# A change to a kernel

A Trainium2 kernel in raw Bass. Each change is traced through the code before it is run; then its result is given, and at the end why.

## The reference

~~~python
import numpy as np
import jax
import jax.numpy as jnp
def _softmax(x, axis=-1):
    return jax.nn.softmax(x, axis=axis)
def _gelu(x):
    return jax.nn.gelu(x, approximate=True)
def _silu(x):
    return jax.nn.silu(x)
def _sigmoid(x):
    return jax.nn.sigmoid(x)
def _layernorm(x, axis=-1, eps=1e-05):
    m = jnp.mean(x, axis=axis, keepdims=True)
    v = jnp.var(x, axis=axis, keepdims=True)
    return (x - m) / jnp.sqrt(v + eps)
def _scatter_add(tgt, idx, src, axis=0):
    return tgt.at[idx].add(src)
def _segment_sum(src, seg, n):
    return jax.ops.segment_sum(src, seg, n)
kernel_name = 'mk_rec_standalone_d1_rec_r8_17ae1a'
def setup_inputs(seed: int=0):
    np.random.seed(seed)
    _w = jnp.asarray
    def _rec_inputs():
        import jax
        import jax.numpy as jnp
        _rk = jax.random.key(seed)
        r_x = -0.000104943 + 0.999951 * jax.random.normal(jax.random.fold_in(_rk, 1), (1024, 24, 1024), jnp.float32)
        return r_x
    r_x = _rec_inputs()
    def _L0_rec_setup():
        import jax, jax.numpy as jnp
        import numpy as np
        B = 1024
        T = 24
        S = 1024
        key = jax.random.key(seed)
        k1, k2, k3, k4, k5 = jax.random.split(key, 5)
        x = jax.random.normal(k1, (B, T, S), dtype=jnp.float32)
        W1 = jax.random.normal(k2, (S, T), dtype=jnp.float32) * (1.0 / np.sqrt(T))
        b1 = jax.random.normal(k3, (S,), dtype=jnp.float32) * 0.01
        W2 = jax.random.normal(k4, (S, S), dtype=jnp.float32) * (1.0 / np.sqrt(S))
        b2 = jax.random.normal(k5, (S,), dtype=jnp.float32) * 0.01
        return {'x': x, 'W1': W1, 'b1': b1, 'W2': W2, 'b2': b2}
    _L0_rec_all = _L0_rec_setup()
    _L0_rec_in = {k: v for k, v in _L0_rec_all.items() if k in ('W1', 'b1', 'W2', 'b2')}
    del _L0_rec_all
    return {'r_x': r_x, 'L0_rec_W1': _L0_rec_in['W1'], 'L0_rec_b1': _L0_rec_in['b1'], 'L0_rec_W2': _L0_rec_in['W2'], 'L0_rec_b2': _L0_rec_in['b2']}
def reference(r_x, L0_rec_W1, L0_rec_b1, L0_rec_W2, L0_rec_b2):
    import jax
    import jax.numpy as jnp
    def _L0_rec_ref(x, W1, b1, W2, b2):
        import jax, jax.numpy as jnp
        import numpy as np
        B = 1024
        T = 24
        S = 1024
        h = jax.nn.sigmoid(jnp.einsum('bts,st->bs', x, W1) + b1)
        return h @ W2.T + b2
    y = _L0_rec_ref(r_x, L0_rec_W1, L0_rec_b1, L0_rec_W2, L0_rec_b2)
    return y
_drawn_inputs = setup_inputs
def setup_inputs(seed=0):
    import zlib
    import numpy as np
    out = dict(_drawn_inputs(seed))
    spreads = {}
    factors = {'L0_rec_b1': 8.0, 'L0_rec_b2': 3.149}
    for name, (base, spread) in spreads.items():
        noise = np.random.default_rng([zlib.crc32(name.encode()), seed]).standard_normal(out[name].shape)
        drawn = base * np.exp(spread * noise) if base else spread * noise
        out[name] = jnp.asarray(drawn.astype(out[name].dtype))
    for name, factor in factors.items():
        out[name] = (out[name] * factor).astype(out[name].dtype)
    return out
~~~

## The kernel

This version passes the check below.

~~~python
from contextlib import ExitStack
import concourse.bass as bass
from concourse import mybir
F32 = mybir.dt.float32
F32R = mybir.dt.float32r
ALU = mybir.AluOpType
ACT = mybir.ActivationFunctionType
P = 128
BANK = 512
STAGES = (
    (0, 0, 4, 0, (2, 3, 5, 7, 9, 11, 13, 15, 17, 18), "keep"),
    (0, 4, 6, 0, (0, 2, 3, 5, 6, 8, 9, 11, 12, 14, 15, 17), "last"),
    (4, 0, 6, 6, (0, 2, 3, 5, 6, 8, 9, 11, 12, 14, 18, 20, 21, 23), "keep"),
    (4, 4, 6, 10, (1, 3, 4, 6, 7, 9, 11, 13), "last"),
)
CUT = 2
NC = 4
def rec_kernel(nc, x, W1, b1, W2, b2, out):
    B, T, S = x.shape
    O = W2.shape[0]
    JT = BANK // P
    SC = S // P
    OH = O // BANK
    NS = len(STAGES)
    LAST = NS - 1
    RING = 5
    NATS = 6
    XBANKS = 6
    REST = 12
    assert (B, T, S, O) == (2 * BANK, 24, 1024, 1024)
    pools = [s[2] for s in STAGES]
    splits = [s[3] for s in STAGES]
    fate = [s[5] for s in STAGES]
    NK0, NK = pools[0], max(pools)
    HALF = JT // 2
    halves = [[(0, CUT), (CUT, JT - CUT)] if r else [(0, JT)] for r in splits]
    loads = [[(t, 0, JT) for t in range(pools[i], T - splits[i])] for i in range(NS)]
    for i in range(NS):
        loads[i] += [(t, *half) for half in halves[i] for t in range(T - splits[i], T) if splits[i]]
    units = []
    for i in range(NS):
        order = []
        for t, row, n in loads[i]:
            if t == T - 2:
                order += [("n", 0, c, row, n) for c in range(NC)]
            order += [("x", t, c, row, n) for c in range(NC)]
        units.append(order)
    first_unit = [sum(len(o) for o in units[:i]) for i in range(NS)]
    UNITS = sum(len(o) for o in units)
    sums = [[(c, *half) for half in halves[i] for c in range(NC)] for i in range(NS)]
    sums[LAST] = [(c, 0, CUT) for c in range(NC)] + [(c, j, 1) for j in range(CUT, JT) for c in range(NC)]
    first_sum = [sum(len(o) for o in sums[:i]) for i in range(NS)]
    TAIL = NC
    OUTS = OH * JT
    kept_at = [OUTS * sum(f == "keep" for f in fate[:i]) for i in range(NS)]
    added_at = [OUTS * sum(f != "keep" for f in fate[:i]) for i in range(NS)]
    SUBS = JT // min(CUT, JT - CUT)
    held, use_end, signals = {}, [], {}
    for i in range(NS):
        for v, (t, row, n) in enumerate(loads[i]):
            if v and n < JT and loads[i][v - 1][2] == n and held[i, loads[i][v - 1][0], loads[i][v - 1][1]][1] + 2 <= JT // n:
                sub = held[i, loads[i][v - 1][0], loads[i][v - 1][1]][1] + 1
            else:
                use_end.append(0)
                sub = 0
            use = len(use_end) - 1
            signals[use % RING, sub] = signals.get((use % RING, sub), 0) + 16
            held[i, t, row] = (use, sub, signals[use % RING, sub])
            use_end[use] = first_unit[i] + units[i].index(("x", t, NC - 1, row, n))
    parts = [(i, k, f) for i in range(NS) for k in range(pools[i]) for f in range(2)]
    first_part = [2 * sum(pools[:i]) for i in range(NS)]
    def sum_turned(i, f):
        return first_unit[i] + max(v for v, u in enumerate(units[i])
                                   if u[0] == "n" and u[3] < (f + 1) * HALF and u[3] + u[4] > f * HALF) + 1
    def sums_made(m):
        return m + 1 - 2 * (parts[m][0] + 1)
    def sum_end(i, p):
        c, row, n = sums[i][p]
        return first_unit[i] + max(v for v, u in enumerate(units[i]) if u[2] == c and u[3] <= row < u[3] + u[4]) + 1
    def sum_of(i, c, j):
        return max(p for p, (sc, row, n) in enumerate(sums[i]) if sc == c and row <= j < row + n)
    def unit_before(i, v):
        c, row, n = units[i][v][2:]
        same = [w for w in range(v) if units[i][w][2] == c and units[i][w][3] < row + n and units[i][w][3] + units[i][w][4] > row]
        return same[-1] if same else None
    x_v = x.rearrange("(j p) t s -> p j t s", p=P)
    out_v = out.rearrange("(j p) o -> p j o", p=P)
    w2_v = W2.rearrange("(h j p) s -> h p j s", p=P, j=JT)
    with ExitStack() as ctx:
        def sb(name, shape, dt=F32):
            return ctx.enter_context(nc.sbuf_tensor(name, shape, dt))
        def sem(name):
            return ctx.enter_context(nc.semaphore(name))
        ring = sb("ring", [P, RING, JT, BANK])
        nat = sb("nat", [P, NATS, HALF, BANK])
        w_hi = sb("w_hi", [P, SC, O], F32R)
        w_lo = sb("w_lo", [P, SC, O], F32R)
        y = sb("y", [P, JT, O])
        acc = sb("acc", [P, NC, BANK])
        h = sb("h", [P, NC, BANK])
        h_hi = sb("h_hi", [P, NC, BANK], F32R)
        h_lo = sb("h_lo", [P, NC, BANK], F32R)
        w1all = sb("w1all", [P, NK, S])
        b2x = sb("b2x", [P, O], F32R)
        ones = sb("ones", [P, P], F32R)
        w1 = sb("w1", [P, SC * T])
        b1row = sb("b1row", [SC, P])
        b1col = sb("b1col", [P, SC])
        ident = sb("ident", [P, P])
        xbank = [ctx.enter_context(nc.psum_tensor(f"xbank{n}", [P, BANK], F32)) for n in range(XBANKS)]
        pbank = [ctx.enter_context(nc.psum_tensor(f"pbank{n}", [P, BANK], F32)) for n in range(2)]
        x_loaded = [[sem(f"x_loaded{n}_{k}") for k in range(SUBS)] for n in range(RING)]
        nat_loaded = [sem(f"nat_loaded{n}") for n in range(NATS)]
        w2_loaded = [sem(f"w2_loaded{n}") for n in range(OH)]
        w1_loaded = sem("w1_loaded")
        b1_loaded = sem("b1_loaded")
        b2_loaded = sem("b2_loaded")
        b2_zeroed = sem("b2_zeroed")
        b2_rounded = sem("b2_rounded")
        b2_ready = sem("b2_ready")
        ones_ready = sem("ones_ready")
        ident_zeroed = sem("ident_zeroed")
        ident_ready = sem("ident_ready")
        set_turned = sem("set_turned")
        set_kept = sem("set_kept")
        w2_turned = sem("w2_turned")
        w_hi_ready = sem("w_hi_ready")
        w_lo_ready = sem("w_lo_ready")
        unit_turned = sem("unit_turned")
        unit_added = sem("unit_added")
        nat_weighed = sem("nat_weighed")
        nat_added = sem("nat_added")
        h_ready = sem("h_ready")
        h_hi_ready = sem("h_hi_ready")
        h_lo_ready = sem("h_lo_ready")
        tail_hi = sem("tail_hi")
        tail_lo = sem("tail_lo")
        out_summed = sem("out_summed")
        part_kept = sem("part_kept")
        y_added = sem("y_added")
        group_stored = [sem(f"group_stored{n}") for n in range(2)]
        stored = sem("stored")
        block = ctx.enter_context(nc.Block())
        def out_half(n):
            j, oh = divmod(n, OH)
            return j, slice(oh * BANK, (oh + 1) * BANK)
        def steps_of(i):
            return 3 * NC + (fate[i] == "keep")
        def part_end(i):
            return first_unit[i] + max(v for v, u in enumerate(units[i]) if u[3] == 0) + 1
        AHEAD = 16
        LATE = 8
        HEAD = OH * CUT * steps_of(LAST)
        STRETCHES = (
            (OUTS * steps_of(0), first_unit[1] + 2 * NC, first_unit[1] + len(units[1]) * 4 // 5),
            (OUTS * steps_of(1), first_unit[2] + 2 * NC, part_end(2) + NC),
            (AHEAD, part_end(2) + 2 * NC, first_unit[3]),
            (OUTS * steps_of(2) - AHEAD - LATE, first_unit[3], part_end(3)),
            (LATE, part_end(3), part_end(3) + 2 * NC),
            (HEAD - REST, part_end(3) + 2 * NC, UNITS),
        )
        tiles_to = [0]
        for order in units:
            for unit in order:
                tiles_to.append(tiles_to[-1] + unit[4])
        def steps_due(u):
            due = 0
            for steps, a, b in STRETCHES:
                if u >= a:
                    due += -(-steps * (tiles_to[min(u + 1, b)] - tiles_to[a]) // (tiles_to[b] - tiles_to[a]))
            return due
        def steps_to(outs):
            return sum(steps_of(g // OUTS) for g in range(outs))
        def out_end(g):
            i, n = divmod(g, OUTS)
            if any(n == OH * row for row, _ in halves[i]):
                return steps_to(g + 1) + 2 * NC + (fate[i] == "keep")
            return steps_to(g + 1)
        def outs_due(u):
            return sum(out_end(g) <= steps_due(u) for g in range((NS - 1) * OUTS + OH * CUT))
        EARLY, SETN = 1 + NK0, 1 + 2 * NK
        SETS = {4 + q: q for q in range(EARLY)}
        SETS.update({38 + 2 * q: EARLY + q for q in range(SETN - EARLY)})
        ROWS = [(0, k) for k in range(NK0)] + [(1, k) for k in range(NK)] + [(0, k) for k in range(NK0, NK)]
        W2S = {14 + 3 * m if m < SC else 58 + 3 * (m - SC): m for m in range(OH * SC)}
        @block.sync
        def _(sp):
            sp.dma_start(w1[:, :].rearrange("p (c t) -> p c t", t=T),
                         W1.rearrange("(c p) t -> p c t", p=P)).then_inc(w1_loaded, 16)
            m = 0
            for i, (j0, c0, _, _, places, _) in enumerate(STAGES):
                for at, (t, row, n) in enumerate(loads[i]):
                    if at in places:
                        s, k, f = parts[m]
                        if m >= NATS and parts[m - NATS][1] < pools[parts[m - NATS][0]] - 1:
                            sp.wait_ge(nat_added, sums_made(m - NATS + 2))
                        elif m >= NATS:
                            sp.wait_ge(unit_turned, sum_turned(parts[m - NATS][0], parts[m - NATS][2]))
                        sj, sc = STAGES[s][0] + HALF * f, STAGES[s][1]
                        sp.dma_start(nat[:, m % NATS, :, :],
                                     x_v[:, sj:sj + HALF, k, sc * P:(sc + NC) * P]).then_inc(nat_loaded[m % NATS], 16)
                        m += 1
                    use, sub, _ = held[i, t, row]
                    if use >= RING and sub == 0:
                        sp.wait_ge(unit_turned, use_end[use - RING] + 1)
                    sp.dma_start(ring[:, use % RING, sub * n:(sub + 1) * n, :],
                                 x_v[:, j0 + row:j0 + row + n, t, c0 * P:(c0 + NC) * P]).then_inc(x_loaded[use % RING][sub], 16)
                    if i == 0 and at == 1:
                        sp.dma_start(y[:, :, :], w2_v[0]).then_inc(w2_loaded[0], 16)
                    if i == 0 and at == 13:
                        sp.wait_ge(w2_turned, SC)
                        sp.dma_start(y[:, :, :], w2_v[1]).then_inc(w2_loaded[1], 16)
            for n in range(OUTS):
                j, cols = out_half(n)
                sp.wait_ge(y_added, added_at[LAST] + n + 1)
                sp.dma_start(out_v[:, JT + j, cols], y[:, j, cols]).then_inc(stored, 16)
            sp.wait_ge(stored, 16 * OUTS)
            sp.wait_ge(group_stored[0], 32)
            sp.wait_ge(group_stored[1], 32)
        @block.tensor
        def _(pe):
            def turn_unit(i, v):
                u = first_unit[i] + v
                kind, t, c, row, n = units[i][v]
                if u >= XBANKS:
                    pe.wait_ge(unit_added, u + 1 - XBANKS)
                end = first_part[i] + 2 * pools[i]
                if kind == "x":
                    use, sub, value = held[i, t, row]
                    if c == 0:
                        pe.wait_ge(x_loaded[use % RING][sub], value)
                elif c == 0:
                    pe.wait_ge(nat_added, sums_made(end - 2 + (row + n - 1) // HALF))
                for a in range(n):
                    if kind == "x":
                        tile = ring[:, use % RING, sub * n + a, c * P:(c + 1) * P]
                    else:
                        tile = nat[:, (end - 2 + (row + a) // HALF) % NATS, (row + a) % HALF, c * P:(c + 1) * P]
                    mm = pe.transpose(xbank[u % XBANKS][:, a * P:(a + 1) * P], tile, ident[:, :])
                mm.then_inc(unit_turned, 1)
            def turn_set(q):
                if q == EARLY:
                    pe.wait_ge(w_lo_ready, SC)
                elif q >= 2:
                    pe.wait_ge(set_kept, q - 1)
                if q == 0:
                    pe.wait_ge(b1_loaded, 16)
                    pe.transpose(pbank[0][:, 0:SC], b1row[:, :], ident[0:SC, 0:SC]).then_inc(set_turned, 1)
                    return
                if q == 1:
                    pe.wait_ge(w1_loaded, 16)
                half, k = ROWS[q - 1]
                for a in range(4):
                    row = w1[:, bass.ds((half * 4 + a) * T + k, 1)].to_broadcast([P, P])
                    mm = pe.transpose(pbank[q % 2][:, a * P:(a + 1) * P], row, ident[:, :])
                mm.then_inc(set_turned, 1)
            def turn_w2(m):
                n, c = divmod(m, SC)
                if c == 0:
                    pe.wait_ge(w2_loaded[n], 16)
                    pe.wait_ge(set_kept, (EARLY, SETN)[n])
                if m >= 2:
                    pe.wait_ge(w_lo_ready, m - 1)
                for j in range(JT):
                    mm = pe.transpose(pbank[m % 2][:, j * P:(j + 1) * P], y[:, j, c * P:(c + 1) * P], ident[:, :])
                mm.then_inc(w2_turned, 1)
            def product_step(step):
                i = max(s for s in range(NS) if steps_to(OUTS * s) <= step)
                per, bias = steps_of(i), int(fate[i] == "keep")
                half = max(r for r, (row, _) in enumerate(halves[i]) if steps_to(OUTS * i) + OH * row * per <= step)
                row = halves[i][half][0]
                k = step - steps_to(OUTS * i) - OH * row * per
                high = 2 * NC + bias
                n, r = divmod(k, per)
                if k < 2 * high:
                    n, r = divmod(k, high)
                elif k < 2 * per:
                    n, r = (k - 2 * high) // NC, high + (k - 2 * high) % NC
                first = n == 0
                n += OH * row
                j, cols = out_half(n)
                if r == 0:
                    if i == 0 and n == 0:
                        pe.wait_ge(w_lo_ready, OH * SC)
                        pe.wait_ge(b2_ready, 1)
                        pe.wait_ge(ones_ready, 1)
                    back, at = divmod(OUTS * i + n - 2, OUTS)
                    if back >= 0 and fate[back] == "keep":
                        pe.wait_ge(part_kept, kept_at[back] + at + 1)
                    if back >= 0 and fate[back] != "keep":
                        pe.wait_ge(y_added, added_at[back] + at + 1)
                rows = slice(j * P, (j + 1) * P)
                if r < bias:
                    pe.matmul(pbank[n % 2][:, :], ones[:, :], b2x[:, cols], start=True, stop=False)
                    return
                if r < high:
                    c, a, w = (r - bias) // 2, h_hi, (w_hi, w_lo)[(r - bias) % 2]
                    if first:
                        pe.wait_ge(h_hi_ready, first_sum[i] + sum_of(i, c, j) + 1)
                else:
                    c, a, w = r - high, h_lo, w_hi
                    if first:
                        pe.wait_ge(h_lo_ready, first_sum[i] + sum_of(i, c, j) + 1)
                mm = pe.matmul(pbank[n % 2][:, :], a[:, c, rows], w[:, STAGES[i][1] + c, cols],
                               start=r == 0, stop=r == per - 1)
                if r == per - 1:
                    mm.then_inc(out_summed, 1)
            pe.wait_ge(ident_ready, 1)
            for i in range(NS):
                for v in range(len(units[i])):
                    turn_unit(i, v)
                    if i == 0 and v in SETS:
                        turn_set(SETS[v])
                    if i == 0 and v in W2S:
                        turn_w2(W2S[v])
                    for step in range(steps_due(first_unit[i] + v - 1), steps_due(first_unit[i] + v)):
                        product_step(step)
            for step in range(steps_due(UNITS - 1), steps_to(OUTS * LAST + OH * CUT)):
                product_step(step)
            for n in range(OH * CUT, OUTS):
                j, cols = out_half(n)
                bank = xbank[(UNITS + n - OH * CUT) % XBANKS]
                pe.wait_ge(unit_added, UNITS - XBANKS + n - OH * CUT + 1)
                for c in range(NC):
                    if n % OH == 0:
                        pe.wait_ge(tail_lo, sum_of(LAST, c, j) - TAIL + 1)
                    for k, (a, w) in enumerate(((h_hi, w_hi), (h_hi, w_lo), (h_lo, w_hi))):
                        mm = pe.matmul(bank[:, :], a[:, c, j * P:(j + 1) * P], w[:, STAGES[LAST][1] + c, cols],
                                       start=c == 0 and k == 0, stop=c == NC - 1 and k == 2)
                mm.then_inc(out_summed, 1)
        @block.vector
        def _(dve):
            def add_unit(i, v):
                u = first_unit[i] + v
                kind, t, c, row, n = units[i][v]
                bank, total = xbank[u % XBANKS][:, :n * P], acc[:, c, row * P:(row + n) * P]
                weight = w1[:, bass.ds((STAGES[i][1] + c) * T + t, 1)]
                dve.wait_ge(unit_turned, u + 1)
                before = unit_before(i, v)
                if before is None:
                    if i > 0:
                        dve.wait_ge(h_ready, first_sum[i - 1] + sum_of(i - 1, c, JT - 1) + 1)
                    nc.vector.tensor_scalar(total, bank, weight, None, ALU.mult).then_inc(unit_added, 1)
                    return
                dve.wait_ge(unit_added, first_unit[i] + before + 1)
                if kind == "n":
                    nc.vector.tensor_tensor(total, bank, total, ALU.add).then_inc(unit_added, 1)
                else:
                    nc.vector.scalar_tensor_tensor(out=total, in0=bank, scalar=weight, in1=total,
                                                   op0=ALU.mult, op1=ALU.add).then_inc(unit_added, 1)
            def split_w2(m):
                n, c = divmod(m, SC)
                cols = slice(n * BANK, (n + 1) * BANK)
                dve.wait_ge(w_hi_ready, m + 1)
                nc.vector.tensor_tensor(w_lo[:, c, cols], pbank[m % 2][:, :], w_hi[:, c, cols].bitcast(F32),
                                        ALU.subtract).then_inc(w_lo_ready, 1)
            def low_part(i, p):
                c, row, n = sums[i][p]
                rows = slice(row * P, (row + n) * P)
                dve.wait_ge(h_hi_ready, first_sum[i] + p + 1)
                nc.vector.tensor_tensor(h_lo[:, c, rows], h[:, c, rows], h_hi[:, c, rows].bitcast(F32),
                                        ALU.subtract).then_inc(h_lo_ready, 1)
            lows = {}
            for i in range(NS):
                if splits[i]:
                    lows.update({part_end(i) + NC + 2 * c: (i, c) for c in range(NC)})
                if i < LAST:
                    lows.update({first_unit[i + 1] + NC + 2 * c: (i, len(sums[i]) - NC + c) for c in range(NC)})
            def add_out(i, n, bank):
                j, cols = out_half(n)
                dve.wait_ge(out_summed, OUTS * i + n + 1)
                dve.wait_ge(part_kept, kept_at[i - 1] + n + 1)
                nc.vector.tensor_tensor(y[:, j, cols], bank[:, :], y[:, j, cols], ALU.add).then_inc(y_added, 1)
            dve.wait_ge(w1_loaded, 16)
            for i in range(NS):
                for v in range(len(units[i])):
                    u = first_unit[i] + v
                    add_unit(i, v)
                    if i == 0 and v - 2 in W2S:
                        split_w2(W2S[v - 2])
                    if u in lows:
                        low_part(*lows[u])
                    for g in range(outs_due(u - 2), outs_due(u - 1)):
                        if fate[g // OUTS] != "keep":
                            add_out(g // OUTS, g % OUTS, pbank[g % 2])
            for p in range(TAIL, len(sums[LAST])):
                c, j, _ = sums[LAST][p]
                rows = slice(j * P, (j + 1) * P)
                dve.wait_ge(h_ready, first_sum[LAST] + p + 1)
                nc.vector.tensor_copy(h_hi[:, c, rows], h[:, c, rows]).then_inc(tail_hi, 1)
                dve.wait_ge(tail_hi, p - TAIL + 1)
                nc.vector.tensor_tensor(h_lo[:, c, rows], h[:, c, rows], h_hi[:, c, rows].bitcast(F32),
                                        ALU.subtract).then_inc(tail_lo, 1)
            for g in range(outs_due(UNITS - 2), OUTS * LAST + OH * CUT):
                add_out(LAST, g - OUTS * LAST, pbank[g % 2])
            for n in range(OH * CUT, OUTS):
                add_out(LAST, n, xbank[(UNITS + n - OH * CUT) % XBANKS])
        @block.scalar
        def _(act):
            act.dma_start(b1row[:, :], b1.rearrange("(c p) -> c p", p=P)).then_inc(b1_loaded, 16)
            for p in (0, 32):
                act.dma_start(h[p:p + 1, 0:OH, :], b2.rearrange("(a h n) -> a h n", a=1, n=BANK)).then_inc(b2_loaded, 16)
            def keep_set(q):
                act.wait_ge(set_turned, q + 1)
                if q == 0:
                    nc.scalar.copy(b1col[:, :], pbank[0][:, 0:SC]).then_inc(set_kept, 1)
                    return
                half, k = ROWS[q - 1]
                nc.scalar.copy(w1all[:, k, half * BANK:(half + 1) * BANK], pbank[q % 2][:, :]).then_inc(set_kept, 1)
            def high_w2(m):
                n, c = divmod(m, SC)
                act.wait_ge(w2_turned, m + 1)
                nc.scalar.copy(w_hi[:, c, n * BANK:(n + 1) * BANK], pbank[m % 2][:, :]).then_inc(w_hi_ready, 1)
            act.wait_ge(b2_loaded, 32)
            act.wait_ge(b2_zeroed, 1)
            for p in (0, 32):
                nc.scalar.copy(b2x[p:p + 1, :].rearrange("a (h n) -> a h n", n=BANK),
                               h[p:p + 1, 0:OH, :]).then_inc(b2_rounded, 1)
            for q in range(EARLY):
                keep_set(q)
            for m in range(SC):
                high_w2(m)
            for q in range(EARLY, SETN):
                keep_set(q)
            for m in range(SC, OH * SC):
                high_w2(m)
            def keep_out(i, n):
                j, cols = out_half(n)
                if i == 2 and n == 0:
                    act.wait_ge(group_stored[0], 32)
                if i == 2 and n == OUTS // 2:
                    act.wait_ge(group_stored[1], 32)
                act.wait_ge(out_summed, OUTS * i + n + 1)
                nc.scalar.copy(y[:, j, cols], pbank[n % 2][:, :]).then_inc(part_kept, 1)
            def store_tile(j):
                act.wait_ge(y_added, OH * (j + 1))
                act.dma_start(out_v[:, j, :], y[:, j, :]).then_inc(group_stored[j // 2], 16)
            def sigmoid(i, p):
                c, row, n = sums[i][p]
                rows = slice(row * P, (row + n) * P)
                act.wait_ge(unit_added, sum_end(i, p))
                nc.scalar.activation(h[:, c, rows], acc[:, c, rows], ACT.Sigmoid,
                                     bias=b1col[:, bass.ds(STAGES[i][1] + c, 1)]).then_inc(h_ready, 1)
                if i < LAST or p < TAIL:
                    act.wait_ge(h_ready, first_sum[i] + p + 1)
                    nc.scalar.copy(h_hi[:, c, rows], h[:, c, rows]).then_inc(h_hi_ready, 1)
            act.wait_ge(set_kept, 1)
            act.wait_ge(b2_ready, 1)
            kept = 0
            for i in range(NS):
                for half, (row, n) in enumerate(halves[i]):
                    if i == 2 and half == 0:
                        store_tile(0)
                        store_tile(1)
                    if i == 3 and half == 0:
                        store_tile(2)
                        store_tile(3)
                    part = [p for p, s in enumerate(sums[i]) if row <= s[1] < row + n]
                    outs = outs_due(sum_end(i, part[0]) - 1)
                    for g in range(kept, outs):
                        if fate[g // OUTS] == "keep":
                            keep_out(g // OUTS, g % OUTS)
                    kept = outs
                    if i > 0:
                        act.wait_ge(h_lo_ready, min(first_sum[i], first_sum[LAST]))
                        act.wait_ge(out_summed, OUTS * (i - 1) + OH * (row + n))
                    for p in part:
                        sigmoid(i, p)
        @block.gpsimd
        def _(pool):
            nc.gpsimd.memset(ident[:, :], 0.0).then_inc(ident_zeroed, 1)
            pool.wait_ge(ident_zeroed, 1)
            nc.gpsimd.affine_select(out=ident[:, :], in_=ident[:, :], compare_op=ALU.not_equal, fill=1.0, base=0,
                                    pattern=[[-1, P]], channel_multiplier=1).then_inc(ident_ready, 1)
            nc.gpsimd.memset(b2x[:, :].bitcast(F32), 0.0).then_inc(b2_zeroed, 1)
            nc.gpsimd.memset(ones[:, :].bitcast(F32), 1.0).then_inc(ones_ready, 1)
            pool.wait_ge(ones_ready, 1)
            pool.wait_ge(b2_zeroed, 1)
            pool.wait_ge(b2_rounded, 2)
            low = b2x[32:33, :].rearrange("a (h n) -> a h n", n=BANK)
            nc.gpsimd.tensor_tensor(low, h[32:33, 0:OH, :], low.bitcast(F32), ALU.subtract).then_inc(b2_ready, 1)
            pool.wait_ge(b2_ready, 1)
            def weigh(m):
                i, k, f = parts[m]
                c0 = STAGES[i][1]
                row = w1all[:, k, c0 * P:(c0 + NC) * P].unsqueeze(1).to_broadcast([P, HALF, NC * P])
                slot = nat[:, m % NATS, :, :]
                pool.wait_ge(nat_loaded[m % NATS], 16 * (m // NATS + 1))
                if k == 0 and f == 0 and i < 3:
                    pool.wait_ge(set_kept, (EARLY, EARLY + NK, SETN)[i])
                nc.gpsimd.tensor_tensor(slot, slot, row, ALU.mult).then_inc(nat_weighed, 1)
            def add_sum(m):
                k = parts[m][1]
                slot = nat[:, m % NATS, :, :]
                pool.wait_ge(nat_weighed, m + 1)
                if k > 1:
                    pool.wait_ge(nat_added, sums_made(m - 2))
                nc.gpsimd.tensor_tensor(slot, slot, nat[:, (m - 2) % NATS, :, :], ALU.add).then_inc(nat_added, 1)
            for m, (_, k, _) in enumerate(parts):
                weigh(m)
                if k > 0:
                    add_sum(m)
_INS = ["r_x", "L0_rec_W1", "L0_rec_b1", "L0_rec_W2", "L0_rec_b2"]
def kernel(**inputs):
    import numpy as np
    import concourse.bacc as bacc
    from concourse.bass_utils import run_bass_kernel_spmd as run
    nc = bacc.Bacc("TRN2", target_bir_lowering=False, num_devices=1)
    arrays, args = {}, []
    for name in _INS:
        a = np.ascontiguousarray(inputs[name])
        arrays[f"in_{name}"] = a
        args.append(nc.dram_tensor(f"in_{name}", a.shape, mybir.dt.from_np(a.dtype), kind="ExternalInput").ap())
    rows, cols = inputs["r_x"].shape[0], inputs["L0_rec_W2"].shape[0]
    args.append(nc.dram_tensor("out_y", (rows, cols), F32, kind="ExternalOutput").ap())
    rec_kernel(nc, *args)
    r = run(nc, [arrays], core_ids=[0])
    return r.results[0]["out_y"]
~~~

## The check

Each version is built for the chip and then run in the instruction-level simulator with its race detector on. The run must end, and the outputs must be finite and agree with the reference within bounds. A version can fail by a data race, a semaphore race, a deadlock, NaN or inf, wrong values, a read of memory that it has not written, or a refusal by the build. The simulator fills memory that was never written with NaN and refuses most reads of bytes that still belong to an earlier tile. The race detector takes semaphore waits and drains, with what follows from them, as order. Queue order serves between TensorE's matmuls and transposes, except in the row-tile case below; on another engine it does not order a compute instruction's write after an earlier compute instruction's read, whatever the distance. It also counts as data races, when nothing orders them, two engines on one PSUM bank and 32-partition quadrant, reads included; two matmuls from different row tiles of one tiling mode into one bank and quadrant; and two Pool instructions in which different Q7 cores both read or both write the same 16 partitions, the cores being counted from each operand's start partition. A wait on an engine's compute instruction covers its earlier compute instructions. Most reads of SBUF or PSUM bytes last written under another tensor's name are refused, padding included.

## Change 1, to the kernel above

~~~diff
--- before.py
+++ after.py
@@ -8,12 +8,11 @@
 P = 128
 BANK = 512
 STAGES = (
-    (0, 0, 4, 0, (2, 3, 5, 7, 9, 11, 13, 15, 17, 18), "keep"),
-    (0, 4, 6, 0, (0, 2, 3, 5, 6, 8, 9, 11, 12, 14, 15, 17), "last"),
-    (4, 0, 6, 6, (0, 2, 3, 5, 6, 8, 9, 11, 12, 14, 18, 20, 21, 23), "keep"),
-    (4, 4, 6, 10, (1, 3, 4, 6, 7, 9, 11, 13), "last"),
+    (0, 0, 4, 0, (2, 3, 5, 7, 9, 11, 12, 13, 15, 16, 17, 18), "keep"),
+    (0, 4, 7, 0, (0, 1, 3, 4, 5, 7, 8, 9, 11, 12, 13, 14, 15, 16), "last"),
+    (4, 0, 7, 6, (0, 1, 3, 4, 5, 7, 8, 9, 10, 12, 14, 17, 19, 21), "keep"),
+    (4, 4, 7, 8, (0, 1, 2, 4, 5, 6, 8, 9, 11, 13), "last"),
 )
-CUT = 2
 NC = 4
 def rec_kernel(nc, x, W1, b1, W2, b2, out):
     B, T, S = x.shape
@@ -24,9 +23,10 @@
     NS = len(STAGES)
     LAST = NS - 1
     RING = 5
-    NATS = 6
-    XBANKS = 6
+    NATS = 7
+    XBANKS = 5
     REST = 12
+    CUT = JT // 2
     assert (B, T, S, O) == (2 * BANK, 24, 1024, 1024)
     pools = [s[2] for s in STAGES]
     splits = [s[3] for s in STAGES]
@@ -41,9 +41,9 @@
     for i in range(NS):
         order = []
         for t, row, n in loads[i]:
-            if t == T - 2:
+            order += [("x", t, c, row, n) for c in range(NC)]
+            if t == T - 1:
                 order += [("n", 0, c, row, n) for c in range(NC)]
-            order += [("x", t, c, row, n) for c in range(NC)]
         units.append(order)
     first_unit = [sum(len(o) for o in units[:i]) for i in range(NS)]
     UNITS = sum(len(o) for o in units)
@@ -97,7 +97,6 @@
         w_lo = sb("w_lo", [P, SC, O], F32R)
         y = sb("y", [P, JT, O])
         acc = sb("acc", [P, NC, BANK])
-        h = sb("h", [P, NC, BANK])
         h_hi = sb("h_hi", [P, NC, BANK], F32R)
         h_lo = sb("h_lo", [P, NC, BANK], F32R)
         w1all = sb("w1all", [P, NK, S])
@@ -109,6 +108,7 @@
         ident = sb("ident", [P, P])
         xbank = [ctx.enter_context(nc.psum_tensor(f"xbank{n}", [P, BANK], F32)) for n in range(XBANKS)]
         pbank = [ctx.enter_context(nc.psum_tensor(f"pbank{n}", [P, BANK], F32)) for n in range(2)]
+        hbank = ctx.enter_context(nc.psum_tensor("hbank", [P, BANK], F32))
         x_loaded = [[sem(f"x_loaded{n}_{k}") for k in range(SUBS)] for n in range(RING)]
         nat_loaded = [sem(f"nat_loaded{n}") for n in range(NATS)]
         w2_loaded = [sem(f"w2_loaded{n}") for n in range(OH)]
@@ -146,6 +146,8 @@
             return j, slice(oh * BANK, (oh + 1) * BANK)
         def steps_of(i):
             return 3 * NC + (fate[i] == "keep")
+        def h_held(i, p):
+            return hbank[:, :sums[i][p][2] * P]
         def part_end(i):
             return first_unit[i] + max(v for v, u in enumerate(units[i]) if u[3] == 0) + 1
         AHEAD = 16
@@ -196,6 +198,8 @@
                             sp.wait_ge(nat_added, sums_made(m - NATS + 2))
                         elif m >= NATS:
                             sp.wait_ge(unit_turned, sum_turned(parts[m - NATS][0], parts[m - NATS][2]))
+                        if m == NATS - 1:
+                            sp.wait_ge(b2_ready, 1)
                         sj, sc = STAGES[s][0] + HALF * f, STAGES[s][1]
                         sp.dma_start(nat[:, m % NATS, :, :],
                                      x_v[:, sj:sj + HALF, k, sc * P:(sc + NC) * P]).then_inc(nat_loaded[m % NATS], 16)
@@ -276,7 +280,6 @@
                     n, r = divmod(k, high)
                 elif k < 2 * per:
                     n, r = (k - 2 * high) // NC, high + (k - 2 * high) % NC
-                first = n == 0
                 n += OH * row
                 j, cols = out_half(n)
                 if r == 0:
@@ -295,11 +298,11 @@
                     return
                 if r < high:
                     c, a, w = (r - bias) // 2, h_hi, (w_hi, w_lo)[(r - bias) % 2]
-                    if first:
+                    if n % (OH * CUT) == 0:
                         pe.wait_ge(h_hi_ready, first_sum[i] + sum_of(i, c, j) + 1)
                 else:
                     c, a, w = r - high, h_lo, w_hi
-                    if first:
+                    if n % (OH * CUT) == 0:
                         pe.wait_ge(h_lo_ready, first_sum[i] + sum_of(i, c, j) + 1)
                 mm = pe.matmul(pbank[n % 2][:, :], a[:, c, rows], w[:, STAGES[i][1] + c, cols],
                                start=r == 0, stop=r == per - 1)
@@ -323,8 +326,10 @@
                 pe.wait_ge(unit_added, UNITS - XBANKS + n - OH * CUT + 1)
                 for c in range(NC):
                     if n % OH == 0:
-                        pe.wait_ge(tail_lo, sum_of(LAST, c, j) - TAIL + 1)
+                        pe.wait_ge(tail_hi, sum_of(LAST, c, j) - TAIL + 1)
                     for k, (a, w) in enumerate(((h_hi, w_hi), (h_hi, w_lo), (h_lo, w_hi))):
+                        if n % OH == 0 and k == 2:
+                            pe.wait_ge(tail_lo, sum_of(LAST, c, j) - TAIL + 1)
                         mm = pe.matmul(bank[:, :], a[:, c, j * P:(j + 1) * P], w[:, STAGES[LAST][1] + c, cols],
                                        start=c == 0 and k == 0, stop=c == NC - 1 and k == 2)
                 mm.then_inc(out_summed, 1)
@@ -357,15 +362,18 @@
             def low_part(i, p):
                 c, row, n = sums[i][p]
                 rows = slice(row * P, (row + n) * P)
-                dve.wait_ge(h_hi_ready, first_sum[i] + p + 1)
-                nc.vector.tensor_tensor(h_lo[:, c, rows], h[:, c, rows], h_hi[:, c, rows].bitcast(F32),
+                dve.wait_ge(h_ready, first_sum[i] + p + 1)
+                nc.vector.tensor_tensor(h_lo[:, c, rows], h_held(i, p), h_hi[:, c, rows].bitcast(F32),
                                         ALU.subtract).then_inc(h_lo_ready, 1)
             lows = {}
             for i in range(NS):
-                if splits[i]:
-                    lows.update({part_end(i) + NC + 2 * c: (i, c) for c in range(NC)})
-                if i < LAST:
-                    lows.update({first_unit[i + 1] + NC + 2 * c: (i, len(sums[i]) - NC + c) for c in range(NC)})
+                for p in range(len(sums[i]) if i < LAST else TAIL):
+                    c, row, _ = sums[i][p]
+                    if splits[i] and row == 0:
+                        u = part_end(i) + 1 + 2 * c
+                    else:
+                        u = first_unit[i + 1] + c
+                    lows.setdefault(u, []).append((i, p))
             def add_out(i, n, bank):
                 j, cols = out_half(n)
                 dve.wait_ge(out_summed, OUTS * i + n + 1)
@@ -378,8 +386,8 @@
                     add_unit(i, v)
                     if i == 0 and v - 2 in W2S:
                         split_w2(W2S[v - 2])
-                    if u in lows:
-                        low_part(*lows[u])
+                    for piece in lows.get(u, ()):
+                        low_part(*piece)
                     for g in range(outs_due(u - 2), outs_due(u - 1)):
                         if fate[g // OUTS] != "keep":
                             add_out(g // OUTS, g % OUTS, pbank[g % 2])
@@ -387,9 +395,7 @@
                 c, j, _ = sums[LAST][p]
                 rows = slice(j * P, (j + 1) * P)
                 dve.wait_ge(h_ready, first_sum[LAST] + p + 1)
-                nc.vector.tensor_copy(h_hi[:, c, rows], h[:, c, rows]).then_inc(tail_hi, 1)
-                dve.wait_ge(tail_hi, p - TAIL + 1)
-                nc.vector.tensor_tensor(h_lo[:, c, rows], h[:, c, rows], h_hi[:, c, rows].bitcast(F32),
+                nc.vector.tensor_tensor(h_lo[:, c, rows], h_held(LAST, p), h_hi[:, c, rows].bitcast(F32),
                                         ALU.subtract).then_inc(tail_lo, 1)
             for g in range(outs_due(UNITS - 2), OUTS * LAST + OH * CUT):
                 add_out(LAST, g - OUTS * LAST, pbank[g % 2])
@@ -399,7 +405,7 @@
         def _(act):
             act.dma_start(b1row[:, :], b1.rearrange("(c p) -> c p", p=P)).then_inc(b1_loaded, 16)
             for p in (0, 32):
-                act.dma_start(h[p:p + 1, 0:OH, :], b2.rearrange("(a h n) -> a h n", a=1, n=BANK)).then_inc(b2_loaded, 16)
+                act.dma_start(nat[p:p + 1, NATS - 1, :, :], b2.rearrange("(a h n) -> a h n", a=1, n=BANK)).then_inc(b2_loaded, 16)
             def keep_set(q):
                 act.wait_ge(set_turned, q + 1)
                 if q == 0:
@@ -415,7 +421,7 @@
             act.wait_ge(b2_zeroed, 1)
             for p in (0, 32):
                 nc.scalar.copy(b2x[p:p + 1, :].rearrange("a (h n) -> a h n", n=BANK),
-                               h[p:p + 1, 0:OH, :]).then_inc(b2_rounded, 1)
+                               nat[p:p + 1, NATS - 1, :, :]).then_inc(b2_rounded, 1)
             for q in range(EARLY):
                 keep_set(q)
             for m in range(SC):
@@ -438,12 +444,17 @@
             def sigmoid(i, p):
                 c, row, n = sums[i][p]
                 rows = slice(row * P, (row + n) * P)
+                bias = b1col[:, bass.ds(STAGES[i][1] + c, 1)]
                 act.wait_ge(unit_added, sum_end(i, p))
-                nc.scalar.activation(h[:, c, rows], acc[:, c, rows], ACT.Sigmoid,
-                                     bias=b1col[:, bass.ds(STAGES[i][1] + c, 1)]).then_inc(h_ready, 1)
-                if i < LAST or p < TAIL:
-                    act.wait_ge(h_ready, first_sum[i] + p + 1)
-                    nc.scalar.copy(h_hi[:, c, rows], h[:, c, rows]).then_inc(h_hi_ready, 1)
+                tail = i == LAST and p >= TAIL
+                nc.scalar.activation(h_hi[:, c, rows], acc[:, c, rows], ACT.Sigmoid,
+                                     bias=bias).then_inc(tail_hi if tail else h_hi_ready, 1)
+                g = first_sum[i] + p
+                if tail and p > TAIL:
+                    act.wait_ge(tail_lo, p - TAIL)
+                elif g > 0:
+                    act.wait_ge(h_lo_ready, g)
+                nc.scalar.activation(h_held(i, p), acc[:, c, rows], ACT.Sigmoid, bias=bias).then_inc(h_ready, 1)
             act.wait_ge(set_kept, 1)
             act.wait_ge(b2_ready, 1)
             kept = 0
@@ -462,7 +473,6 @@
                             keep_out(g // OUTS, g % OUTS)
                     kept = outs
                     if i > 0:
-                        act.wait_ge(h_lo_ready, min(first_sum[i], first_sum[LAST]))
                         act.wait_ge(out_summed, OUTS * (i - 1) + OH * (row + n))
                     for p in part:
                         sigmoid(i, p)
@@ -478,7 +488,7 @@
             pool.wait_ge(b2_zeroed, 1)
             pool.wait_ge(b2_rounded, 2)
             low = b2x[32:33, :].rearrange("a (h n) -> a h n", n=BANK)
-            nc.gpsimd.tensor_tensor(low, h[32:33, 0:OH, :], low.bitcast(F32), ALU.subtract).then_inc(b2_ready, 1)
+            nc.gpsimd.tensor_tensor(low, nat[32:33, NATS - 1, :, :], low.bitcast(F32), ALU.subtract).then_inc(b2_ready, 1)
             pool.wait_ge(b2_ready, 1)
             def weigh(m):
                 i, k, f = parts[m]
~~~

### Trace

1. Hunks in order.
- `STAGES`: `pools` 4,7,7,7, `splits` 0,0,6,8, new `places`.
- `NATS` 7, `XBANKS` 5, `CUT` still 2.
- "n" units follow t=23.
- `h` removed; PSUM `hbank` and `h_held` added.
- SP waits `b2_ready` at m=6.
- PE: `first` becomes `n % 4 == 0`; the tail waits `tail_hi`, then `tail_lo`.
- `low_part` reads `hbank` on `h_ready`; `lows` moved.
- DVE tail copy removed.
- b2 staged in `nat` slot 6 (DMA, ScalarE copies, Pool subtract).
- `sigmoid` runs twice; one `h_lo_ready` wait removed.

2. Counts. Places 12+14+14+10=50; parts 2·(4+7+7+7)=50. Loads per stage are 20, 17, 23, 25, above the largest places 18, 16, 21, 13. Units are 84, 72, 100, 108: `first_unit` 0, 84, 156, 256, `UNITS` 364, `part_end` 228 and 328, `first_sum` 0, 4, 8, 16. `SETN`=15 puts sets at v=38..56, ahead of `W2S` 58..79; `split_w2` ends at v=81, inside 84. `ROWS` q=5..11 is half 1, matching the wait `EARLY + NK`=12. Split halves hold 6 and 8 loads, so ring subs pair evenly.

3. Space. PSUM: 5+2+1=8 banks. SBUF bytes: ring 40960, nat 28672, w_hi and w_lo 65536, y 16384, acc, h_hi, h_lo 24576, w1all 28672, b2x 4096, small tensors 512+768+512+32+512=2336. Total 211232, below 208 KiB = 212992. The gains of 4096 in `nat` and 4096 in `w1all` equal the 8192 of `h`.

4. b2 in `nat[p:p+1, 6, :, :]`, shape [1,2,512], which matches the b2 view. Can part 6 land early? The chain is `b2_loaded` 32, ScalarE copies, `b2_rounded` 2, Pool subtract, `b2_ready`, then `sp.wait_ge(b2_ready, 1)` at m=6. Only partitions 0 and 32 are read, both written under the name `nat`. The subtract starts at partition 32 while `weigh` starts at 0, so different cores are counted; `pool.wait_ge(b2_ready, 1)` stands between them.

5. Seven slots. Load m reuses the slot of m−7. m=7 waits `sums_made(2)`=1, the add of part 2 that reads part 0. Final parts are 6,7 / 20,21 / 34,35, reloaded at m=13,14 / 27,28 / 41,42, waiting `unit_turned` 84, 156, 228 and 256. Does SP block before loads those units need? Stage 0 issues m=0..11, stage 1 12..25, stage 2 26..39, stage 3 40..49. So m=13, 27 and 41 fall at at=1 of the following stage, after every load of the awaited stage. The finals arrive in time: part 7 at stage 0 at=13, 21 at stage 1 at=12, 34 and 35 at stage 2 at=10 and 12, 48 and 49 at stage 3 at=11 and 13. Each is ahead of the load of t=23 (at=16 for the first halves). No cycle forms.

6. `hbank`, one bank for ScalarE writes and DVE reads. The Trainium skill, PSUM — Partial Sum Buffer, states that two engines on one bank and quadrant collide, and that these engines must write 4-byte types; `hbank` is F32. With g=`first_sum[i] + p`, write g waits `h_lo_ready` ≥ g, which is read g−1 complete; read g waits `h_ready` ≥ g+1. g=0 has no earlier user. g=20 (p=4=`TAIL`) takes the `elif` and waits 20; the lows total 4+4+8+4=20. p=5..11 wait `tail_lo` 1..7. Writes and reads alternate strictly. Read and write use the same `h_held` width, and the subtract has one PSUM input.

7. `h_hi` is read by DVE on `h_ready`, signalled by the second activation; a wait on it covers the first. Both activations read `acc`, so `add_unit`'s wait on `h_ready` still protects `acc`. The removed `h_lo_ready` wait kept a new `h_hi` write behind the old DVE read. Is that lost? Write g follows the wait ≥ g−1 in the previous `sigmoid`. g=4 overwrites what low 0 read (needs 1, has 3); g=7 needs 4, has 6; g=12 needs 5; g=16 needs 9; g=20 needs 13, has 19. PE's reads of old `h_hi` and `h_lo` stay behind `act.wait_ge(out_summed, ...)`, which reaches DVE through `h_ready`. Writing F32R from ScalarE is the output type the removed `copy` had, now through `activation`; the Trainium skill does not say more about it.

8. Does the ScalarE–DVE alternation lock at stage borders? u=84 waits `h_ready` 1, low (0,0) follows at once and gives `h_lo_ready` 1, which frees g=1, which u=85 needs. u=156..159 and 256..259 run alike (g=4..7, 12..15). Stage 0 products start at 92, after the low at 87.

9. Stage 2, first half: lows at 229, 231, 233, 235. ScalarE first needs `y_added` 4 and `out_summed` 12, which is 48 of 96 steps over units 164..232, near u=190. `AHEAD` starts at 236 and needs `h_hi` g=11, freed by the low at 231. Its first step waits `y_added` 7, added by u=233. Step 26 of stage 2 waits `part_kept` 9 at u=262; ScalarE reaches the keeps after g=15, freed at u=258.

10. Stage 3. `steps_due(324)`=216+78=294, so outs 16..22 (ends 222..291) are kept before g=16..19, and out 23 (end 304) after them. Lows sit at 329, 331, 333, 335. PE finishes out 23 at u=335. From 336, n=0 waits `part_kept` 15, and n=1 waits 16, which needs only the low at 333 and `out_summed` 24. All lie behind PE's position. `n % 4 == 0` gives n=0 and 4, the starts of the halves; in unsplit stages n=4 repeats values already met.

11. Tail. Banks are (364+n−4)%5 = 4, 0, 1, 2 for n=4..7, last used by units 359..362; the waits `unit_added` 360..363 match. `tail_hi` counts 1..8 from ScalarE alone, `tail_lo` 1..8 from DVE alone, and k=2 waits `tail_lo` before reading `h_lo`. Odd n reuses rows waited for at n−1. The last 12 steps (n=3) wait `y_added` 10, out 25 with end 328, and `steps_due(362)`=339 places it inside the DVE unit loop. DVE's tail lows depend on ScalarE only, which waits `unit_added` 361..364.

12. Values. `h_lo` is the F32 sigmoid minus `h_hi`, both from the same `acc` and bias. Each stage covers t below `pools[i]` on Pool and the rest on PE and DVE, 24 in all.

13. No fault was found. The riskiest new access is the ScalarE write to `hbank` against the preceding DVE read, closed by `act.wait_ge(h_lo_ready, g)` and `act.wait_ge(tail_lo, p - TAIL)`. A smaller risk is a build refusal of the Sigmoid with F32R output. The version should pass.

Verdict before the run: it passes the check (chance of passing: 85 in 100).

### Result

The version passed the check. It also gave the right result on a Trainium2 chip.

## Why change 1 passed

A near version failed with a data race:

~~~text
PsumBankConflict: PSUM bank conflict (core 0): Activation WRITE(hbank) and the earlier DVE READ(hbank) both use PSUM bank 7, partitions 0-31, and nothing orders them: the earlier instruction is DVE instruction #103 and engine Activation is only synchronized with DVE instructions through #102.
Prior Instruction I-2949 : DVE TensorTensor wait:S[h_ready]>=2 out=[dt.float32r@h_lo_set+256:[[2048, 128], [1, 256]]] in=[dt.float32@hbank_set+256:[[512, 128], [1, 256]], dt.float32@h_hi_set+256:[[2048, 128], [1, 256]]] op=AluOpType.subtract  update:S[h_lo_ready]++1
[cut]
~~~

From that version to this one:

~~~diff
--- before.py
+++ after.py
@@ -48,11 +48,5 @@
     first_unit = [sum(len(o) for o in units[:i]) for i in range(NS)]
     UNITS = sum(len(o) for o in units)
-    PAIRS = [(0, CUT), (CUT, JT - CUT)]
-    sums = []
-    for i in range(NS):
-        if splits[i]:
-            sums.append([(c, *pair) for pair in PAIRS for c in range(NC)])
-        else:
-            sums.append([(c, *pair) for c in range(NC) for pair in PAIRS])
+    sums = [[(c, *half) for half in halves[i] for c in range(NC)] for i in range(NS)]
     sums[LAST] = [(c, 0, CUT) for c in range(NC)] + [(c, j, 1) for j in range(CUT, JT) for c in range(NC)]
     first_sum = [sum(len(o) for o in sums[:i]) for i in range(NS)]
@@ -154,7 +148,5 @@
             return 3 * NC + (fate[i] == "keep")
         def h_held(i, p):
-            n = sums[i][p][2]
-            at = (first_sum[i] + p) % 2 if n == CUT else (p - TAIL) % JT
-            return hbank[:, at * n * P:(at + 1) * n * P]
+            return hbank[:, :sums[i][p][2] * P]
         def part_end(i):
             return first_unit[i] + max(v for v, u in enumerate(units[i]) if u[3] == 0) + 1
@@ -459,10 +451,8 @@
                                      bias=bias).then_inc(tail_hi if tail else h_hi_ready, 1)
                 g = first_sum[i] + p
-                if tail and p - TAIL >= JT:
-                    act.wait_ge(tail_lo, p - TAIL - JT + 1)
-                elif tail:
-                    act.wait_ge(h_lo_ready, first_sum[LAST] + TAIL)
-                elif g >= 2:
-                    act.wait_ge(h_lo_ready, g - 1)
+                if tail and p > TAIL:
+                    act.wait_ge(tail_lo, p - TAIL)
+                elif g > 0:
+                    act.wait_ge(h_lo_ready, g)
                 nc.scalar.activation(h_held(i, p), acc[:, c, rows], ACT.Sigmoid, bias=bias).then_inc(h_ready, 1)
             act.wait_ge(set_kept, 1)
~~~

The easiest place to break was `hbank`, one PSUM bank that ScalarE writes and DVE reads. The deciding rule is in the Trainium skill, PSUM — Partial Sum Buffer: two engines on one bank and quadrant collide even at different addresses, so the guard goes by bank, not by column range. The message agrees: Activation's write and DVE's earlier read share bank 7, partitions 0-31.

The near version gave `h_held` alternating column ranges, `at = (first_sum[i] + p) % 2`, and waited `act.wait_ge(h_lo_ready, g - 1)`. That orders write g only after read g−2, the last user of the same columns. The prior instruction waits `h_ready>=2` and reads at `hbank_set+256`, so it is read g=1. The later write is likely g=2: it waits for `h_lo_ready` 1, which is read 0, and aims at columns 0–255 while read 1 may still be on columns 256–511. Activation is one DVE instruction short, #102 against #103.

This version waits `act.wait_ge(h_lo_ready, g)`, and in the tail `act.wait_ge(tail_lo, p - TAIL)`. Each write then follows read g−1, while `dve.wait_ge(h_ready, first_sum[i] + p + 1)` holds each read behind its write. The first tail sum, g=20, waits for `h_lo_ready` 20 = 4+4+8+4. The near version on a chip: not run.

The trace in hindsight. The forecast was right. Step 6 decided it: it cited the bank-and-quadrant rule and showed that `hbank` writes and reads alternate through `h_lo_ready` ≥ g and `tail_lo` 1..7, the lines the near version lacked. The doubt of steps 7 and 13, a Sigmoid with F32R output, is settled: the build accepted it and the chip gave the right result. Step 3's total of 211232 bytes recounts, and the build accepted the space; its limit of 208 KiB is the approximate figure of the skill, not a printed constant.

To carry over. When a buffer passed between ScalarE and DVE moves from SBUF into one PSUM bank, check that each write waits for the other engine's latest read of that bank, not only for the last read of the same columns. Alternating column ranges inside one bank gives no double buffering across engines.
